# Releasing the adjacency buffer in two parts before the low transposes, and moving the degree matmuls among the first weight transposes

A Trainium2 kernel in raw Bass, reviewed for correctness before it was run.

## The reference

~~~python
import numpy as np
import jax
import jax.numpy as jnp
def _softmax(x, axis=-1):
    return jax.nn.softmax(x, axis=axis)
def _gelu(x):
    return jax.nn.gelu(x, approximate=True)
def _silu(x):
    return jax.nn.silu(x)
def _sigmoid(x):
    return jax.nn.sigmoid(x)
def _layernorm(x, axis=-1, eps=1e-05):
    m = jnp.mean(x, axis=axis, keepdims=True)
    v = jnp.var(x, axis=axis, keepdims=True)
    return (x - m) / jnp.sqrt(v + eps)
def _scatter_add(tgt, idx, src, axis=0):
    return tgt.at[idx].add(src)
def _segment_sum(src, seg, n):
    return jax.ops.segment_sum(src, seg, n)
kernel_name = 'mk_gps_d1_gnn_r8_0c7856'
def setup_inputs(seed: int=0):
    np.random.seed(seed)
    _w = jnp.asarray
    def _rec_inputs():
        import jax
        import jax.numpy as jnp
        _gk = jax.random.key(seed)
        x = -0.0003019 + 1 * jax.random.normal(jax.random.fold_in(_gk, 1), (1250, 1024), jnp.float32)
        src = jax.random.randint(jax.random.fold_in(_gk, 2), (40000,), 0, 1250, jnp.int32)
        dst = jnp.minimum((1250 * jax.random.uniform(jax.random.fold_in(_gk, 3), (40000,)) ** 2.0).astype(jnp.int32), 9999)
        _o = jnp.argsort(dst, stable=True)
        src = src[_o]
        dst = dst[_o]
        return (x, src, dst)
    x, src, dst = _rec_inputs()
    def _L0_gnn_setup():
        import jax, jax.numpy as jnp
        import numpy as np
        N = 2500
        E = 40000
        D_IN = 1024
        D_OUT = 1024
        key = jax.random.key(seed)
        k1, k2, k3, k4 = jax.random.split(key, 4)
        x = jax.random.normal(k1, (N, D_IN), dtype=jnp.float32)
        edge_index = jax.random.randint(k2, (2, E), 0, N, dtype=jnp.int64)
        W = jax.random.normal(k3, (D_OUT, D_IN), dtype=jnp.float32) * (1.0 / np.sqrt(D_IN))
        b = jax.random.normal(k4, (D_OUT,), dtype=jnp.float32) * 0.01
        return {'x': x, 'edge_index': edge_index, 'W': W, 'b': b}
    _L0_gnn_all = _L0_gnn_setup()
    _L0_gnn_in = {k: v for k, v in _L0_gnn_all.items() if k in ('W', 'b')}
    del _L0_gnn_all
    def _L0_mix_setup():
        import jax, jax.numpy as jnp
        import numpy as np
        B, N, C, H = (4, 1024, 1024, 16)
        D = C // H
        key = jax.random.key(seed)
        k1, k2, k3 = jax.random.split(key, 3)
        scale_in = 1.0 / np.sqrt(C)
        return {'x': jax.random.normal(k1, (B, N, C), dtype=jnp.float32), 'w_qkv': jax.random.normal(k2, (C, 3 * C), dtype=jnp.float32) * scale_in, 'b_qkv': jnp.zeros((3 * C,), dtype=jnp.float32), 'w_proj': jax.random.normal(k3, (C, C), dtype=jnp.float32) * scale_in, 'b_proj': jnp.zeros((C,), dtype=jnp.float32)}
    _L0_mix_all = _L0_mix_setup()
    _L0_mix_in = {k: v for k, v in _L0_mix_all.items() if k in ('w_qkv', 'b_qkv', 'w_proj', 'b_proj')}
    del _L0_mix_all
    def _L0_ffn_setup():
        import jax, jax.numpy as jnp
        import numpy as np
        BLOCK = 32
        W_BITS = 4
        ACT_BITS = 16
        def act_qdq(x):
            qmax = 2.0 ** (ACT_BITS - 1) - 1.0
            scale = jnp.maximum(jnp.max(jnp.abs(x)) / qmax, 1e-12)
            return jnp.clip(jnp.round(x / scale), -qmax - 1.0, qmax) * scale
        def fixed_qdq_u16(x):
            scale = 1.0 / 65536.0
            return jnp.clip(jnp.round(x / scale), 0.0, 65535.0) * scale
        def lpbq_dequant(w):
            O, I = w.shape
            qmax = 2.0 ** (W_BITS - 1) - 1.0
            wb = w.reshape(O, I // BLOCK, BLOCK)
            s = jnp.maximum(jnp.max(jnp.abs(wb), axis=-1, keepdims=True) / qmax, 1e-12)
            wq = jnp.clip(jnp.round(wb / s), -qmax - 1.0, qmax) * s
            return wq.reshape(O, I)
        key = jax.random.key(seed)
        k1, k2, k3, k4 = jax.random.split(key, 4)
        B, S, H, I = (2, 512, 1024, 384)
        x = jax.random.normal(k1, (B, S, H), jnp.float32)
        w_gate = jax.random.normal(k2, (I, H), jnp.float32) * 0.02
        w_up = jax.random.normal(k3, (I, H), jnp.float32) * 0.02
        w_down = jax.random.normal(k4, (H, I), jnp.float32) * 0.02
        return {'x': x, 'w_gate': w_gate, 'w_up': w_up, 'w_down': w_down}
    _L0_ffn_all = _L0_ffn_setup()
    _L0_ffn_in = {k: v for k, v in _L0_ffn_all.items() if k in ('w_gate', 'w_up', 'w_down')}
    del _L0_ffn_all
    return {'x': x, 'src': src, 'dst': dst, 'L0_gnn_W': _L0_gnn_in['W'], 'L0_gnn_b': _L0_gnn_in['b'], 'L0_mix_w_qkv': _L0_mix_in['w_qkv'], 'L0_mix_b_qkv': _L0_mix_in['b_qkv'], 'L0_mix_w_proj': _L0_mix_in['w_proj'], 'L0_mix_b_proj': _L0_mix_in['b_proj'], 'L0_ffn_w_gate': _L0_ffn_in['w_gate'], 'L0_ffn_w_up': _L0_ffn_in['w_up'], 'L0_ffn_w_down': _L0_ffn_in['w_down']}
def reference(x, src, dst, L0_gnn_W, L0_gnn_b, L0_mix_w_qkv, L0_mix_b_qkv, L0_mix_w_proj, L0_mix_b_proj, L0_ffn_w_gate, L0_ffn_w_up, L0_ffn_w_down):
    import jax
    import jax.numpy as jnp
    def _L0_gnn_ref(x, edge_index, W, b):
        import jax, jax.numpy as jnp
        import numpy as np
        N = 2500
        E = 40000
        D_IN = 1024
        D_OUT = 1024
        num_nodes = x.shape[0]
        self_idx = jnp.arange(num_nodes, dtype=edge_index.dtype)
        ei = jnp.concatenate([edge_index, jnp.stack([self_idx, self_idx], axis=0)], axis=1)
        row, col = (ei[0], ei[1])
        h = jnp.einsum('nd,od->no', x, W) + b
        deg = jnp.zeros((num_nodes,), dtype=h.dtype).at[row].add(1.0)
        deg_inv_sqrt = deg ** (-0.5)
        norm = deg_inv_sqrt[row] * deg_inv_sqrt[col]
        msg = norm[:, None] * h[col]
        out = jax.ops.segment_sum(msg, row, num_segments=num_nodes)
        return out
    def _L0_mix_ref(x, w_qkv, b_qkv, w_proj, b_proj):
        import jax, jax.numpy as jnp
        import numpy as np
        B, N, C, H = (4, 1024, 1024, 16)
        D = C // H
        Bx, Nx, Cx = x.shape
        qkv = x @ w_qkv + b_qkv
        qkv = qkv.reshape(Bx, Nx, 3, H, D)
        qkv = jnp.transpose(qkv, (2, 0, 3, 1, 4))
        q, k, v = (qkv[0], qkv[1], qkv[2])
        q = jax.nn.elu(q) + 1.0
        k = jax.nn.elu(k) + 1.0
        kv = jnp.einsum('bhnd,bhne->bhde', k, v)
        out = jnp.einsum('bhnd,bhde->bhne', q, kv)
        z = 1.0 / (jnp.einsum('bhnd,bhd->bhn', q, k.sum(axis=2)) + 1e-08)
        out = out * z[..., None]
        out = jnp.transpose(out, (0, 2, 1, 3)).reshape(Bx, Nx, Cx)
        out = out @ w_proj + b_proj
        return out
    def _L0_ffn_ref(x, w_gate, w_up, w_down):
        import jax, jax.numpy as jnp
        import numpy as np
        BLOCK = 32
        W_BITS = 4
        ACT_BITS = 16
        def act_qdq(x):
            qmax = 2.0 ** (ACT_BITS - 1) - 1.0
            scale = jnp.maximum(jnp.max(jnp.abs(x)) / qmax, 1e-12)
            return jnp.clip(jnp.round(x / scale), -qmax - 1.0, qmax) * scale
        def fixed_qdq_u16(x):
            scale = 1.0 / 65536.0
            return jnp.clip(jnp.round(x / scale), 0.0, 65535.0) * scale
        def lpbq_dequant(w):
            O, I = w.shape
            qmax = 2.0 ** (W_BITS - 1) - 1.0
            wb = w.reshape(O, I // BLOCK, BLOCK)
            s = jnp.maximum(jnp.max(jnp.abs(wb), axis=-1, keepdims=True) / qmax, 1e-12)
            wq = jnp.clip(jnp.round(wb / s), -qmax - 1.0, qmax) * s
            return wq.reshape(O, I)
        x = act_qdq(x)
        up = act_qdq(x @ lpbq_dequant(w_up).T)
        gate = act_qdq(x @ lpbq_dequant(w_gate).T)
        sig = fixed_qdq_u16(jax.nn.sigmoid(gate))
        gate = act_qdq(gate * sig)
        o = act_qdq(gate * up)
        return o @ lpbq_dequant(w_down).T
    edge_index = jnp.stack([src, dst])
    xn = _layernorm(x, axis=-1)
    x = x + _L0_gnn_ref(xn, edge_index, L0_gnn_W, L0_gnn_b) + _L0_mix_ref(xn[None], L0_mix_w_qkv, L0_mix_b_qkv, L0_mix_w_proj, L0_mix_b_proj)[0]
    x = x + _L0_ffn_ref(_layernorm(x, axis=-1)[None], L0_ffn_w_gate, L0_ffn_w_up, L0_ffn_w_down)[0]
    return x
_drawn_inputs = setup_inputs
def setup_inputs(seed=0):
    import zlib
    import numpy as np
    out = dict(_drawn_inputs(seed))
    spreads = {'L0_mix_b_qkv': (0.0, 0.1), 'L0_mix_b_proj': (0.0, 0.1)}
    factors = {'L0_gnn_b': 6.066}
    for name, (base, spread) in spreads.items():
        noise = np.random.default_rng([zlib.crc32(name.encode()), seed]).standard_normal(out[name].shape)
        drawn = base * np.exp(spread * noise) if base else spread * noise
        out[name] = jnp.asarray(drawn.astype(out[name].dtype))
    for name, factor in factors.items():
        out[name] = (out[name] * factor).astype(out[name].dtype)
    return out
~~~

## The kernel before

This version passed the check below.

Parts that the change does not touch are left out, as marked.

~~~python
from contextlib import ExitStack
import concourse.bass as bass
from concourse import mybir
F32 = mybir.dt.float32
F32R = mybir.dt.float32r
F16 = mybir.dt.float16
BF16 = mybir.dt.bfloat16
I32 = mybir.dt.int32
ALU = mybir.AluOpType
ACT = mybir.ActivationFunctionType
AX = mybir.AxisListType
ds = bass.ds
MAGIC = 1.5 * 2.0 ** 23
QMAX = 32767.0
WMAX = 7.0
FLOOR = 1e-12
def gps_layer(nc, x, src, dst, w_gnn, b_gnn, w_qkv, b_qkv, w_proj, b_proj, w_gate, w_up, w_down, out):
    N, D = x.shape
    P = 125
    T = N // P
    KD = D // 128
    E = src.shape[0]
    Q = 4
    G = E // (P * Q)
    HC = 512
    NH, HD = 16, 64
    HK = HC // 2
    NPAIR = NH // 2
    I = w_up.shape[0]
    KI = I // 128
    CW = 418
    CS = (N - CW) // 2
    NC = 3
    BLK = 32
    NB = D // BLK
    AW = [(0, 417), (417, 417), (834, 416)]
    assert T * P == N and G * Q * P == E and G <= 128 and CS * 2 + CW == N and CS % 2 == 0
    top = [(nc.sbuf_base + 31) // 32 * 32]
    def size(shape, dt):
        width = 2 if dt in (F16, BF16) else 4
        for n in shape[1:]:
            width *= n
# ... lines 43 to 46 left out
    def place(name, shape, dt, at=None):
        return nc.alloc_sbuf_tensor_at(name, shape, dt, offset=region(size(shape, dt)) if at is None else at)
    def pack(at, end, *tensors):
        made = []
# ... lines 51 to 55 left out
    RX = region(T * D * 4)
    R1 = region(T * D * 4)
    R2 = region(T * D * 4)
    RA = region(size([P, T, N], F32))
    RW = region(2 * KD * HC * 4)
    end = top[0]
    Q1 = R2 + 2 * KD * N * 4
    X = place("X", [P, T, D], F32, RX)
    xn = place("xn", [P, T, D], F32, R1)
    (Ei, Ef) = pack(R2, RA,
        ("Ei", [G, 2, Q * P], I32), ("Ef", [G, 2, Q * P], F32))
    Ac = place("Ac", [P, T, N], F32, RA)
    (S1H, D1H, iota16, eT, gp1, rev, ov, ovt, zrow, zerob) = pack(RW, end,
        ("S1H", [P, Q, N], BF16), ("D1H", [P, Q, 128], BF16),
        ("iota16", [P, N], F16), ("eT", [P, G, 2, Q], F32),
        ("gp1", [T, G], F32), ("rev", [T, G], F32), ("ov", [T, G], F32), ("ovt", [T, G], F32),
        ("zrow", [P, 418], BF16), ("zerob", [P, 128], BF16))
    (xTh, xTl, RK, L) = pack(R2, RW,
        ("xTh", [128, KD, N], F32R), ("xTl", [128, KD, N], F32R),
        ("RK", [128, 2, 2, HC], F32),
        ("L", [128, NPAIR // 2, 128], F32))
    (WAh, WAl) = pack(RW, end, ("WAh", [128, KD, HC], F32R), ("WAl", [128, KD, HC], F32R))
    (WBh, WBl, hst) = pack(R1, R2, ("WBh", [128, KD, HC], F32R), ("WBl", [128, KD, HC], F32R),
        ("hst", [P, 4, HC], F32))
    WS = [(WAh, WAl), (WBh, WBl)]
    (wr, bg, fr, FSh, FSl, Dacc) = pack(RX, R1,
        ("wr", [128, 2, D], F32),
        ("bg", [P, D], F32),
        ("fr", [128, 2, D], F32),
        ("FSh", [128, KD, 128], F32R), ("FSl", [128, KD, 128], F32R),
        ("Dacc", [P, N], F32))
    KV = place("KV", [P, T, HC], F32, RX)
    (tmp, bkv) = pack(R1 - (2 * D + 4 * HK) * 4, R1,
        ("tmp", [P, 4, HK], F32),
        ("bkv", [P, 2 * D], F32))
    (Q0h, Q0l) = pack(RX, R1, ("Q0h", [128, NPAIR // 2, N], F32R), ("Q0l", [128, NPAIR // 2, N], F32R))
    (Q1h, Q1l) = pack(R1, R2, ("Q1h", [128, NPAIR // 2, N], F32R), ("Q1l", [128, NPAIR // 2, N], F32R))
    QS = [(Q0h, Q0l), (Q1h, Q1l)]
    (Q0u, Q0v) = pack(RX, R1, ("Q0u", [128, NPAIR // 2, N], F32), ("Q0v", [128, NPAIR // 2, N], F32))
    (Q1u, Q1v) = pack(R1, R2, ("Q1u", [128, NPAIR // 2, N], F32), ("Q1v", [128, NPAIR // 2, N], F32))
    QF = [(Q0u, Q0v), (Q1u, Q1v)]
    (MBh, MBl, xs, bp) = pack(R2, RA, ("MBh", [128, NPAIR, HC], F32R), ("MBl", [128, NPAIR, HC], F32R),
        ("xs", [P, 3, HC], F32), ("bp", [P, HC], F32))
    MS = [(place("MAh", [128, NPAIR, HC], F32R, RW), place("MAl", [128, NPAIR, HC], F32R, RW + KD * HC * 4)), (MBh, MBl)]
    Ar = place("Ar", [P, T, N], F32R, RA)
    X1 = place("X1", [P, T, D], F32, R2)
    HS = [pack(r, r + T * D * 4, (f"hs{n}h", [P, T, HC], F32R), (f"hs{n}l", [P, T, HC], F32R)) for n, r in enumerate((RX, R1))]
    hr = place("hr", [P, 8, HC], F32, RW)
    x2 = place("x2", [P, 2, D], F32, end - 2 * D * 4)
    x2T = place("x2T", [128, KD, N], F32, RX)
    xqh = place("xqh", [128, KD, N], F32R, RA)
    xql = place("xql", [128, KD, N], F32R, R1)
    (Wuh, Wul) = pack(RW, end - 2 * D * 4, ("Wuh", [128, KD, I], F32R), ("Wul", [128, KD, I], F32R))
    (Wgh, Wgl, up) = pack(RX, R1, ("Wgh", [128, KD, I], F32R), ("Wgl", [128, KD, I], F32R), ("up", [128, KI, N], F32))
    (gate, sig) = pack(RW, end, ("gate", [128, KI, N], F32), ("sig", [128, KI, N], F32))
    (oh, ol) = pack(RA, RW, ("oh", [128, KI, N], F32R), ("ol", [128, KI, N], F32R))
    (Wdh, Wdl) = pack(R1, R2, ("Wdh", [128, KI, D], F32R), ("Wdl", [128, KI, D], F32R))
    ident = place("ident", [128, 128], F32)
    KVB = place("KVB", [128, NPAIR, 128], F32)
    mask = place("mask", [128, 128], F32)
    ones = place("ones", [128, 2], F32)
    b8 = place("b8", [KD, 128], F32, R2 + 16384)
    bq = place("bq", [128, KD], F32)
    ksum = place("ksum", [128, NPAIR], F32)
    U = place("U", [T, T], F32, R2 + 17408)
    tb = place("tb", [T, 2], F32)
    cmm = place("cmm", [G, 2], F32)
    tl = place("tl", [T, 8], F32)
    bnd = place("bnd", [1, 3 * T + 2], I32)
    small = place("small", [128, 170], F32)
    bst = place("bst", [P, 2, 6], F32)
    bag = place("bag", [P, 2], F32)
    wmx = place("wmx", [128, 2, 2, NB], F32)
    assert top[0] <= nc.sbuf_usable_end, (top[0], nc.sbuf_usable_end)
    A_d = nc.dram_tensor("A_d", [N, N], F32, kind="Internal").ap()
    h_d = nc.dram_tensor("h_d", [N, D], F32, kind="Internal").ap()
    y_d = nc.dram_tensor("y_d", [N, D], F32, kind="Internal").ap()
    W_d = nc.dram_tensor("W_d", [3, 2, 128, 3 * D], F32, kind="Internal").ap()
    s1 = small[0:P, 0:T]; negm = small[0:P, T:2 * T]; s2 = small[0:P, 2 * T:3 * T]
    rstd = small[0:P, 3 * T:4 * T]; nmr = small[0:P, 4 * T:5 * T]
    deg = small[0:P, 5 * T:6 * T]; dis = small[0:P, 6 * T:7 * T]
    mhalf = small[0:P, 7 * T:8 * T]
    var2 = small[0:P, 8 * T:9 * T]; rstd2 = small[0:P, 9 * T:10 * T]
    nmr2 = small[0:P, 10 * T:11 * T]; m2 = small[0:P, 11 * T:12 * T]
    amax = small[:, 120:140]
    gmax = small[:, 140:150]
    sc = small[:, 150:170]
    CONSTS = 18
    GJ = 8
    FJ = 9
    AFTER = dict(zip((0, 1, 3, 4, 5, 7, 8, 10, 11, 12, 14, 15, 16), range(4, GJ + FJ)))
    QUANT = dict(zip((0, 2, 4, 6, 7, 9, 10, 12, 13), range(GJ, GJ + FJ)))
    SPLIT0 = {9: 0, 13: 1, 17: 2, 18: 3}
    SCALED = (7, 9)
    NQ = 2 * NC * 4
    PIECE = [(0, CW), (CW, CS), (CW + CS, CS)]
    def weight_tile(n):
        if n < GJ:
            b, loads = n % 2, n // 2 + 1
        else:
            b = (2, 3, 0, 1)[(n - GJ) % 4]
            loads = (n - GJ) // 4 + 1 + (GJ // 2 if b < 2 else 0)
        return (wr, fr)[b // 2][:, b % 2, :], b, 16 * loads
    ctx = ExitStack()
    with ctx:
        bank = [ctx.enter_context(nc.psum_tensor(f"bank{i}", [128, 512], F32)) for i in range(8)]
        def sem(name):
            return ctx.enter_context(nc.semaphore(name))
        s_consts = sem("consts")
        s_ld_e = sem("ld_e")
        s_ld_x = sem("ld_x")
        s_ld_bq = sem("ld_bq")
        s_ef = sem("ef")
        s_cmm_ready = sem("cmm_ready")
        s_e_tr = sem("e_tr")
        s_eT_ready = sem("eT_ready")
        s_rng_mm = sem("rng_mm")
        s_rng_ready = sem("rng_ready")
        s_row_mm = sem("row_mm")
        s_bnd_ready = sem("bnd_ready")
        s_oh_ready = sem("oh_ready")
        s_oh_free = sem("oh_free")
        s_a_mm = sem("a_mm")
        s_a_ev = sem("a_ev")
        s_self_loops = sem("self_loops")
        s_d_acc = sem("d_acc")
        s_a_st = sem("a_st")
        s_deg_mm = sem("deg_mm")
        s_deg_cp = sem("deg_cp")
        s_dmax = sem("dmax")
        s_dmax_all = sem("dmax_all")
        s_flag = sem("flag")
        s_dis_ready = sem("dis_ready")
        s_sum1 = sem("sum1")
        s_mean1 = sem("mean1")
        s_sum2 = sem("sum2")
        s_rstd_ready = sem("rstd_ready")
        s_xn_ready = sem("xn_ready")
        s_tr_mm = sem("tr_mm")
        s_tr_hi = sem("tr_hi")
        s_tr_lo = sem("tr_lo")
        s_ld_j0 = sem("ld_j0")
        s_ld_j1 = sem("ld_j1")
        s_ld_j2 = sem("ld_j2")
        s_ld_j3 = sem("ld_j3")
        s_ld_bg = sem("ld_bg")
        s_wt_mm = sem("wt_mm")
        s_wt_hi = sem("wt_hi")
        s_wt_lo = sem("wt_lo")
        s_f_st = sem("f_st")
        s_h_mm = sem("h_mm")
        s_h_b = sem("h_b")
        s_hst0 = sem("hst0")
        s_hst1 = sem("hst1")
        s_hst2 = sem("hst2")
        s_hst3 = sem("hst3")
        s_fq = sem("fq")
        s_f_ready = sem("f_ready")
# ... lines 214 to 311 left out
        def _(sp):
# ... lines 313 to 317 left out
            sp.dma_start(X[:], x.rearrange("(t p) d -> p t d", p=P)).then_inc(s_ld_x, 16)
            def piece(n):
                c, kp = divmod(n, 4)
                if n >= 2 and n - 2 < 24:
                    sp.wait_ge(s_sp_lo, n - 1)
                elif n >= 2:
                    sp.wait_ge(s_m_mm, 2 * (n - 2 - 24 + 1))
                for half in range(2):
                    if c < 4:
                        w = wk[:, 2 * kp:2 * kp + 2, D * (1 + half) + HK * c:D * (1 + half) + HK * (c + 1)]
                    else:
                        c0 = HC * (c % 2) + HK * half
                        w = (wk if c < 6 else wp)[:, 2 * kp:2 * kp + 2, c0:c0 + HK]
                    sp.dma_start(RK[:, n % 2, :, HK * half:HK * (half + 1)], w).then_inc(s_ld_k[n % 2], 16)
            sp.wait_ge(s_xn_ready, T)
            sp.dma_start(bg[:], b_gnn.partition_broadcast(P)).then_inc(s_ld_bg, 16)
            down = w_down.rearrange("(p a) i -> p (a i)", p=128)
            for n in range(GJ + FJ):
                f = n - GJ
                to, b, _loads = weight_tile(n)
                if f < 0:
                    rows = w_gnn[128 * n:128 * (n + 1), :]
                elif f < 3:
                    rows = down[:, D * f:D * (f + 1)]
                else:
                    w, a = divmod(f - 3, KI)
                    rows = (w_gate, w_up)[w][128 * a:128 * (a + 1), :]
                if n == 2:
                    for t in range(T):
                        sp.wait_ge(s_self_loops, t + 1)
                        sp.dma_start(A_d[P * t:P * (t + 1), :], Ac[:, t, :]).then_inc(s_a_st, 16)
                if 2 <= n < GJ:
                    sp.wait_ge(s_wt_mm, 2 * (n - 1))
                elif f in (2, 3) or f >= 4:
                    sp.wait_ge(s_wt_mm, 2 * (n - 3))
                sp.dma_start(to, rows).then_inc(s_ld_j[b], 16)
                if f == 3:
                    sp.wait_ge(s_a_st, 16 * T)
                    piece(0)
                    piece(1)
                    sp.wait_ge(s_deg_mm, 1)
                    sp.dma_start(bkv[:], b_qkv[D:3 * D].partition_broadcast(P)).then_inc(s_ld_bk, 16)
                if f in (7, 8):
                    piece(f - 5)
            for n in range(4, 28):
                piece(n)
            xt = x.rearrange("(t p) d -> t p d", p=P)
            yt = y_d.rearrange("(t p) d -> t p d", p=P)
            ht = h_d.rearrange("(t p) d -> t p d", p=P)
            sp.wait_ge(s_q_mm, NQ)
            sp.dma_start(bp[:], b_proj[cols(0)].partition_broadcast(P)).then_inc(s_ld_bp, 16)
            for i in range(3):
                sp.dma_start(xs[:, i, :], xt[i][:, cols(0)]).then_inc(s_xs[i], 16)
            for n in range(28, 32):
                piece(n)
            def gnn_features(n):
                if n >= 8:
                    sp.wait_ge(s_hs_lo, n - 7)
                sp.dma_start(hr[:, n % 8, :], ht[n % T][:, cols(n // T)]).then_inc(s_hr[n % 8], 16)
            for i in range(3, 2 * T):
                if i == T:
                    sp.wait_ge(s_m_mm, 2 * NPAIR)
                    sp.dma_start(Ar[:].bitcast(F32), A_d.rearrange("(t p) n -> p t n", p=P)).then_inc(s_ld_a, 16)
                    sp.wait_ge(s_p_ev, T)
                    sp.dma_start(bp[:], b_proj[cols(1)].partition_broadcast(P)).then_inc(s_ld_bp, 16)
                if i == T + 4:
                    sp.wait_ge(s_p_mm, T)
                    for n in range(4):
# ... lines 386 to 416 left out
        def _(pool):
# ... lines 418 to 422 left out
            const(pool.memset(U[:], 1.0))
            const(pool.memset(ones[:], 1.0))
            const(pool.memset(small[:], 0.0))
            const(pool.memset(KVB[:], 0.0))
            const(pool.memset(zrow[:], 0.0))
            const(pool.memset(zerob[:], 0.0))
            const(pool.iota(iota16[:], pattern=[[1, N]], base=0, channel_multiplier=0, allow_small_or_imprecise_dtypes=True))
            const(pool.iota(gp1[:], pattern=[[1, G]], base=1, channel_multiplier=0, allow_small_or_imprecise_dtypes=True))
            const(pool.iota(rev[:], pattern=[[-1, G]], base=G, channel_multiplier=0, allow_small_or_imprecise_dtypes=True))
            const(pool.iota(tb[:, 0:1], pattern=[[0, 1]], base=0, channel_multiplier=P, allow_small_or_imprecise_dtypes=True))
            const(pool.iota(tb[:, 1:2], pattern=[[0, 1]], base=P - 1, channel_multiplier=P, allow_small_or_imprecise_dtypes=True))
            pool.wait_ge(s_consts, 13)
            const(pool.affine_select(out=ident[:], in_=ident[:], compare_op=ALU.not_equal, fill=1.0, base=0, pattern=[[-1, 128]], channel_multiplier=1))
# ... lines 436 to 449 left out
            pool.wait_ge(s_xn_ready, T)
            pool.memset(Dacc[:], 0.0).then_inc(s_d_acc, 1)
            with pool.Fori(0, T) as t:
                pool.wait_ge(s_a_ev, t + 3)
                own = Ac[:, ds(t, 1), ds(P * t, P)].rearrange("p a n -> p (a n)")
                pool.tensor_tensor(own, own, ident[0:P, 0:P], ALU.add).then_inc(s_self_loops, 1)
                pool.wait_ge(s_self_loops, t + 1)
                pool.wait_ge(s_d_acc, t + 1)
                pool.tensor_tensor(Dacc[:], Dacc[:], Ac[:, ds(t, 1), :].rearrange("p a n -> p (a n)"), ALU.add).then_inc(s_d_acc, 1)
            pool.wait_ge(s_deg_cp, 2)
            pool.tensor_tensor(dis, deg, mhalf, ALU.pow).then_inc(s_dis_ready, 1)
# ... lines 461 to 463 left out
            for i in range(2 * T):
# ... lines 465 to 467 left out
                if n >= GJ:
# ... lines 469 to 471 left out
                    for part, t in enumerate((FSh, FSl)):
                        if f < 3:
                            to = W_d[0, part][:, D * f:D * (f + 1)].rearrange("p (k n) -> p k n", n=128)
                        else:
                            w, a = divmod(f - 3, KI)
                            to = W_d[1 + w, part].rearrange("p (k n) -> p k n", n=I)[:, :, 128 * a:128 * (a + 1)]
# ... lines 478 to 667 left out
        def _(dve):
# ... lines 669 to 676 left out
            for i in range(2):
                dve.tensor_copy(eT[:, :, i, :], bank[6 + i][0:P, 0:Q * G].rearrange("p (q g) -> p g q", q=Q)).then_inc(s_eT_ready, 1)
            dve.tensor_copy(bq[:], bank[7][:, Q * G:Q * G + KD]).then_inc(s_deg_cp, 1)
            dve.wait_ge(s_rng_mm, 1)
            dve.tensor_scalar(ovt[:], bank[0][0:T, 0:G], tb[:, 1:2], None, ALU.is_le).then_inc(s_rng_ready, 1)
# ... lines 682 to 692 left out
            dve.tensor_scalar(tl[:, 3:4], tl[:, 2:3], float(G - 2), None, ALU.min).then_inc(s_rng_ready, 1)
            dve.wait_ge(s_rng_ready, 8)
            dve.tensor_scalar(tl[:, 4:5], tl[:, 3:4], 2.0, None, ALU.add).then_inc(s_rng_ready, 1)
            dve.wait_ge(s_rng_ready, 9)
            dve.tensor_tensor(tl[:, 5:6], tl[:, 1:2], tl[:, 4:5], ALU.max).then_inc(s_rng_ready, 1)
            dve.wait_ge(s_rng_ready, 10)
            dve.tensor_tensor(tl[:, 6:7], tl[:, 5:6], tl[:, 3:4], ALU.subtract).then_inc(s_rng_ready, 1)
            dve.wait_ge(s_row_mm, 1)
            dve.tensor_copy(ovt[0:1, 0:3 * T], bank[2][0:1, 0:3 * T]).then_inc(s_rng_ready, 1)
            dve.wait_ge(s_rng_ready, 12)
            dve.tensor_tensor(ov[0:1, 0:T], ovt[0:1, 0:T], ovt[0:1, T:2 * T], ALU.subtract).then_inc(s_rng_ready, 1)
            dve.tensor_copy(bnd[0:1, T:3 * T], ovt[0:1, T:3 * T]).then_inc(s_bnd_ready, 1)
            dve.wait_ge(s_rng_ready, 13)
            dve.tensor_scalar(bnd[0:1, 0:T], ov[0:1, 0:T], float(G), None, ALU.add).then_inc(s_bnd_ready, 1)
            dve.wait_ge(s_bnd_ready, 2)
            dve.sem_inc(s_oh_free, Q)
            dve.sem_inc(s_a_ev, 2)
            dve.sem_inc(s_kvt_a, 4)
            dve.sem_inc(s_kvt_d, 2)
            dve.wait_ge(s_eT_ready, 2)
            with dve.Fori(0, T) as t:
                first = dve.value_load(bnd[0:1, ds(t, 1)], min_val=0, max_val=2 * G)
                begin = dve.value_load(bnd[0:1, ds(t + T, 1)], min_val=0, max_val=G * T)
                last = dve.value_load(bnd[0:1, ds(t + 2 * T, 1)], min_val=2, max_val=G * T)
                with dve.Fori(begin, last) as step:
                    g = dve.snap(nc.s_assert_within(step + first - G, 0, G - 1, skip_runtime_bounds_check_because='the steps of a tile take groups from its first to its last'))
                    for q in range(Q):
                        dve.wait_ge(s_oh_free, step * Q + q + 1)
                        dve.tensor_scalar(D1H[:, q, 0:P], iota16[:, ds(t * P, P)], eT[:, ds(g, 1), 0, q], None, ALU.is_equal)
                        dve.tensor_scalar(S1H[:, q, :], iota16[:], eT[:, ds(g, 1), 1, q], None, ALU.is_equal).then_inc(s_oh_ready, 1)
            dve.wait_ge(s_a_st, 16 * T)
            n = 0
            for k in range(KD):
                for a in range(0, T, 4):
                    w = P * min(4, T - a)
                    dve.wait_ge(s_tr_hi, n + 1)
                    dve.tensor_tensor(xTl[:, k, P * a:P * a + w], bank[(6 + n) % 8][:, 0:w], f32(xTh[:, k, P * a:P * a + w]), ALU.subtract).then_inc(s_tr_lo, 1)
                    n += 1
            dve.wait_ge(s_deg_mm, 1)
            dve.tensor_copy(deg, bank[0][0:P, 0:T]).then_inc(s_deg_cp, 1)
            dve.wait_ge(s_deg_cp, 2)
            dve.tensor_reduce(gmax[0:P, 9:10], deg, AX.X, ALU.max).then_inc(s_dmax, 1)
            cq = [0]
            def link(i):
                cq[0] += 1
                i.then_inc(s_fq, 1)
                dve.wait_ge(s_fq, cq[0])
            def quantise_weight(n):
                w, b, loads = weight_tile(n)
                w3 = w.rearrange("p (b e) -> p b e", e=BLK)
                scales = wmx[:, n % 2, 0, :]
                inverse = wmx[:, n % 2, 1, :]
                dve.wait_ge(s_ld_j[b], loads)
                if n >= GJ + 2:
                    dve.wait_ge(s_f_ready, n - GJ - 1)
                link(dve.tensor_reduce(scales, w3, AX.X, ALU.max, apply_absolute_value=True))
                link(dve.tensor_scalar(scales, scales, 1.0 / WMAX, FLOOR, ALU.mult, ALU.max))
                link(dve.reciprocal(inverse, scales))
                link(dve.tensor_tensor(w3, w3, inverse.unsqueeze(2).to_broadcast([128, NB, BLK]), ALU.mult))
                link(dve.tensor_scalar(w, w, MAGIC, MAGIC, ALU.add, ALU.subtract))
                link(dve.tensor_scalar(w, w, WMAX, -WMAX - 1.0, ALU.min, ALU.max))
            def low(n):
                for u in (2 * n, 2 * n + 1):
# ... lines 756 to 758 left out
                    if n < GJ:
                        h, a = divmod(n, 4)
                        at = (slice(0, 128), slice(b, b + 4), slice(128 * a, 128 * (a + 1)))
                        dve.tensor_tensor(WS[1 - h][1][at], ps, f32(WS[1 - h][0][at]), ALU.subtract).then_inc(s_wt_lo, 1)
                    else:
                        if u % 2 == 0 and n > GJ:
                            dve.wait_ge(s_f_st, 32 * (n - GJ))
# ... lines 766 to 867 left out
            for i in range(2 * T):
# ... lines 869 to 875 left out
                if h == 1:
# ... lines 877 to 886 left out
                    if t >= 1:
                        dve.wait_ge(s_x2_ready, t)
                        dve.tensor_reduce(amax[0:P, t - 1:t], x2[0:P, (t - 1) % 2, :], AX.X, ALU.max, apply_absolute_value=True).then_inc(s_x2_max, 1)
            dve.wait_ge(s_x2_ready, T)
            dve.tensor_reduce(amax[0:P, T - 1:T], x2[0:P, (T - 1) % 2, :], AX.X, ALU.max, apply_absolute_value=True).then_inc(s_x2_max, 1)
            dve.wait_ge(s_x2_max, T)
            cc = [0]
# ... lines 894 to 924 left out
            def maximum(t, i):
                sweep(lambda c, at: dve.tensor_reduce(amax[:, c:c + 1], t[:, :, at], AX.XY, ALU.max, apply_absolute_value=True))
                dve.wait_ge(s_sweep, NC * passes[0])
                dve.tensor_reduce(amax[:, 10 + i:11 + i], amax[:, 0:NC], AX.X, ALU.max).then_inc(s_am2, 1)
                dve.wait_ge(s_am2, i + 1)
            for c, (a, w) in enumerate(PIECE):
                dve.wait_ge(s_u_ev, KI * (c + 1))
                dve.tensor_reduce(amax[:, c:c + 1], up[:, :, a:a + w], AX.XY, ALU.max, apply_absolute_value=True).then_inc(s_sweep, 1)
            passes[0] = 1
            dve.wait_ge(s_sweep, NC)
# ... lines 935 to 940 left out
            for c, (a, w) in enumerate(PIECE):
                dve.wait_ge(s_u_ev, KI * (NC + c + 1))
                dve.tensor_reduce(amax[:, c:c + 1], gate[:, :, a:a + w], AX.XY, ALU.max, apply_absolute_value=True).then_inc(s_sweep, 1)
            passes[0] += 1
            dve.wait_ge(s_sweep, NC * passes[0])
# ... lines 946 to 948 left out
            def to_integers(scale, n, finish):
                for c, (a, w) in enumerate(PIECE):
                    v = gate[:, :, a:a + w]
                    if c == 0:
                        dve.tensor_scalar(v, v, scale, MAGIC, ALU.mult, ALU.add).then_inc(s_gate_i, 1)
                        dve.wait_ge(s_gate_i, 4 * n + 1)
                    else:
                        dve.wait_ge(s_gate_r, 2 * n + c)
                    dve.tensor_scalar(v, v, MAGIC + QMAX, MAGIC, ALU.min, ALU.subtract).then_inc(s_gate_i, 1)
# ... lines 958 to 988 left out
            for t in range(T):
                for h in range(2):
                    n = 2 * t + h
                    at = X1[:, t, :].rearrange("r (p a) -> r a p", a=KD)[:, 4 * h:4 * h + 4, :]
                    dve.wait_ge(s_dn_mm, n + 1)
                    dve.scalar_tensor_tensor(out=at, in0=bank[n % 8][0:P, :].rearrange("r (a p) -> r a p", a=4), scalar=sc[0:P, 8:9], in1=at, op0=ALU.mult, op1=ALU.add).then_inc(s_dn_ev, 1)
        @block.tensor
        def _(pe):
# ... lines 997 to 1001 left out
            pe.wait_ge(s_ld_bq, 16)
            pe.transpose(bank[7][:, Q * G:Q * G + KD], b8[:], ident[0:KD, 0:KD]).then_inc(s_e_tr, 1)
            pe.wait_ge(s_cmm_ready, 2)
            for i in range(2):
                m = pe.matmul(bank[i][0:T, 0:G], cmm[:, i:i + 1].to_broadcast([G, T]), ident[0:G, 0:G], start=True, stop=True)
            m.then_inc(s_rng_mm, 1)
            pe.wait_ge(s_rng_ready, 11)
            pe.matmul(bank[2][0:1, 0:T], tl[:, 3:4], ident[0:T, 0:T], start=True, stop=True)
            pe.matmul(bank[2][0:1, T:2 * T], tl[:, 6:7], U[:], start=True, stop=True)
            pe.matmul(bank[2][0:1, 2 * T:3 * T], tl[:, 6:7], U[:], start=True, stop=False)
            pe.matmul(bank[2][0:1, 2 * T:3 * T], tl[:, 6:7], ident[0:T, 0:T], start=False, stop=True).then_inc(s_row_mm, 1)
            pe.wait_ge(s_bnd_ready, 2)
            with pe.Fori(0, T // 2) as tt:
                for par in range(2):
# ... lines 1016 to 1019 left out
                    for b, (a, w) in enumerate(AW):
                        pe.matmul(bank[3 * par + b][0:P, 0:w], zerob[:, 0:P], zrow[:, 0:w], start=True, stop=False, skip_group_check=True)
                    with pe.Fori(begin, last) as step:
                        for q in range(Q):
                            pe.wait_ge(s_oh_ready, step * Q + q + 1)
                            for b, (a, w) in enumerate(AW):
                                m = pe.matmul(bank[3 * par + b][0:P, 0:w], D1H[:, q, 0:P], S1H[:, q, a:a + w], start=False, stop=False, skip_group_check=True)
                            m.then_inc(s_oh_free, 1)
                    for b, (a, w) in enumerate(AW):
                        m = pe.matmul(bank[3 * par + b][0:P, 0:2], zerob[:, 0:P], zrow[:, 0:2], start=False, stop=True, skip_group_check=True)
                    m.then_inc(s_a_mm, 1)
            def product(to, terms, count, more=False, begun=False):
                last = -1 if more else len(terms) * count - 1
                n = 0
                for k in range(count):
                    for left, right in terms:
                        m = pe.matmul(to, left(k), right(k), start=(n == 0 and not begun), stop=(n == last))
                        n += 1
                return m
            pe.wait_ge(s_xn_ready, T)
            n = 0
            for k in range(KD):
                for a in range(0, T, 4):
                    if n in (2, 5):
                        pe.wait_ge(s_a_ev, T + 1 + n // 5)
                    if n >= 8:
                        pe.wait_ge(s_tr_lo, n - 7)
                    for t in range(a, min(a + 4, T)):
                        m = pe.transpose(bank[(6 + n) % 8][:, P * (t - a):P * (t - a + 1)], xn[:, t, 128 * k:128 * (k + 1)], ident[0:P, 0:P])
                    m.then_inc(s_tr_mm, 1)
                    n += 1
            pe.wait_ge(s_tr_lo, n)
            pe.wait_ge(s_d_acc, T + 1)
            for t in range(T):
                m = pe.matmul(bank[0][0:P, t:t + 1], Dacc[:, P * t:P * (t + 1)], ones[0:P, 0:1], start=True, stop=True)
            m.then_inc(s_deg_mm, 1)
            def transposed_weights(n):
                rows, b, loads = weight_tile(n)
                if n < GJ:
                    pe.wait_ge(s_ld_j[b], loads)
                else:
                    pe.wait_ge(s_f_ready, n - GJ + 1)
                for u in (2 * n, 2 * n + 1):
                    if u >= 4:
                        pe.wait_ge(s_wt_lo, u - 3)
                    for q in range(4):
                        b = 4 * (u % 2) + q
                        m = pe.transpose(bank[4 + u % 4][:, 128 * q:128 * (q + 1)], rows[:, 128 * b:128 * (b + 1)], ident[:])
                    m.then_inc(s_wt_mm, 1)
            for n in range(4):
                transposed_weights(n)
            pe.wait_ge(s_deg_cp, 2)
            for i in range(2 * T):
                h, t = divmod(i, T)
                if t == 0:
                    pe.wait_ge(s_wt_lo, 8 * (h + 1))
                if i >= 4:
                    pe.wait_ge(s_h_b, i - 3)
                Wh, Wl = WS[1 - h]
                product(bank[i % 4][0:P, :], (
                    (lambda k: xTh[:, k, P * t:P * (t + 1)], lambda k: Wh[:, k, :]),
                    (lambda k: xTh[:, k, P * t:P * (t + 1)], lambda k: Wl[:, k, :]),
                    (lambda k: xTl[:, k, P * t:P * (t + 1)], lambda k: Wh[:, k, :])), KD).then_inc(s_h_mm, 1)
                if i in AFTER:
                    transposed_weights(AFTER[i])
            pe.wait_ge(s_wt_lo, 2 * (GJ + FJ))
            def kv_tiles(j, tiles):
                Wh, Wl = WS[1 - j % 2]
                for t in tiles:
                    pe.wait_ge(s_sp_lo, j * 4 + 4)
                    pe.wait_ge(s_kv_free, j * T + t + 1)
                    product(bank[t % 5][0:P, :], (
                        (lambda k: xTh[:, k, P * t:P * (t + 1)], lambda k: Wh[:, k, :]),
                        (lambda k: xTh[:, k, P * t:P * (t + 1)], lambda k: Wl[:, k, :]),
                        (lambda k: xTl[:, k, P * t:P * (t + 1)], lambda k: Wh[:, k, :])), KD).then_inc(s_kv_mm, 1)
            def kv_products(j):
                pe.wait_ge(s_kv_ready, (j + 1) * T + 2)
                pe.wait_ge(s_kvt_a, j * 4 + 4)
                pe.wait_ge(s_kvt_d, j * 2 + 2)
                for pr in range(2):
                    for t in range(T):
                        pe.matmul(bank[5 + pr][:, 0:128], KV[:, t, HK + 128 * pr:HK + 128 * (pr + 1)], KV[:, t, 128 * pr:128 * (pr + 1)], start=(t == 0), stop=(t == T - 1))
                    for t in range(T):
                        m = pe.matmul(bank[5 + pr][:, 128:129], KV[:, t, 128 * pr:128 * (pr + 1)], ones[0:P, 0:1], start=(t == 0), stop=(t == T - 1))
                m.then_inc(s_kvt_mm, 1)
            def query_tile(i):
# ... lines 1106 to 1111 left out
                product(bank[m][:, 0:CW], (
                    (lambda k: Wh[:, k, 128 * m:128 * (m + 1)], lambda k: xTh[:, k, CS * c:CS * c + CW]),
                    (lambda k: Wh[:, k, 128 * m:128 * (m + 1)], lambda k: xTl[:, k, CS * c:CS * c + CW]),
                    (lambda k: Wl[:, k, 128 * m:128 * (m + 1)], lambda k: xTh[:, k, CS * c:CS * c + CW])), KD).then_inc(s_q_mm, 1)
            kv_tiles(0, range(2))
            for j in range(4):
                kv_tiles(j, range(2, T))
                if j < 3:
                    kv_tiles(j + 1, range(2))
                else:
                    pe.wait_ge(s_kv_free, 4 * T + 2)
                    query_tile(0)
                    query_tile(1)
                kv_products(j)
            def denominators(i):
# ... lines 1127 to 1130 left out
                if i >= 2:
                    pe.wait_ge(s_q_dp, i - 1)
                pe.matmul(bank[4 + i % 2][:, o:CW], L[:, m, :], QF[half][0][:, m, CS * c + o:CS * c + CW], start=True, stop=True).then_inc(s_q_den, 1)
            query_tile(2)
            pe.wait_ge(s_kvt_d, 10)
# ... lines 1136 to 1142 left out
            def matrix(i):
                h, p = divmod(i, NPAIR)
                n = 24 + i // 2
                if i < 4:
                    pe.wait_ge(s_q_r, NQ - 3 + i)
                else:
                    pe.wait_ge(s_m_lo, i - 3)
                if i % 2 == 0:
                    pe.wait_ge(s_ld_k[n % 2], 32 * (n // 2 + 1))
                pe.matmul(bank[i % 4][:, :], KVB[:, p, :], RK[:, n % 2, p % 2, :], start=True, stop=True).then_inc(s_m_mm, 1)
            for i in range(3):
                matrix(i)
# ... lines 1155 to 1205 left out
            for g in range(2):
                Wh, Wl = ((Wuh, Wul), (Wgh, Wgl))[g]
                pe.wait_ge((s_ld_wu, s_ld_wg)[g], 32)
                for c in range(NC):
# ... lines 1210 to 1216 left out
                    for i in range(KI):
                        n = (g * NC + c) * KI + i
                        if n >= 8:
                            pe.wait_ge(s_u_ev, n - 7)
                        product(bank[n % 8][:, 0:CW], high(i), KD, more=True)
                    if g == 0:
                        pe.wait_ge(s_xq_lo, 2 * (c + 1))
                    for i in range(KI):
                        n = (g * NC + c) * KI + i
                        product(bank[n % 8][:, 0:CW], low(i), KD, begun=True).then_inc(s_u_mm, 1)
            pe.wait_ge(s_ld_wd, 32)
            pe.wait_ge(s_u_ev, 2 * KI * NC)
            Wh, Wl = [w[:].rearrange("p k n -> p (k n)").rearrange("p (a b n) -> p a b n", b=KI, n=128) for w in (Wdh, Wdl)]
            for t0 in range(0, T, 2):
# ... lines 1231 to 1233 left out
                for t, h in four:
# ... lines 1235 to 1237 left out
                    product(bank[i % 8][0:P, :], (
                        (lambda k: oh[:, k, P * t:P * (t + 1)], lambda k: Wh[:, 4 * h:4 * h + 4, k, :]),
                        (lambda k: oh[:, k, P * t:P * (t + 1)], lambda k: Wl[:, 4 * h:4 * h + 4, k, :])), KI, more=True)
                pe.wait_ge(s_o_lo, reach)
                for t, h in four:
                    i = 2 * t + h
                    product(bank[i % 8][0:P, :], (
                        (lambda k: ol[:, k, P * t:P * (t + 1)], lambda k: Wh[:, 4 * h:4 * h + 4, k, :]),), KI, begun=True).then_inc(s_dn_mm, 1)
_INS = ["x", "src", "dst", "L0_gnn_W", "L0_gnn_b", "L0_mix_w_qkv", "L0_mix_b_qkv", "L0_mix_w_proj", "L0_mix_b_proj",
        "L0_ffn_w_gate", "L0_ffn_w_up", "L0_ffn_w_down"]
def kernel(**inputs):
# ... lines 1249 to 1254 left out
    for name in _INS:
        a = _np.ascontiguousarray(inputs[name])
        arrays[f"in_{name}"] = a
        args.append(nc.dram_tensor(f"in_{name}", a.shape, _mybir.dt.from_np(a.dtype), kind="ExternalInput").ap())
    out = nc.dram_tensor("out_x", inputs["x"].shape, _mybir.dt.float32, kind="ExternalOutput").ap()
# ... lines 1260 to 1263 left out
~~~

## The change

The low half of the transposed features, `xTl`, lies over only part of the adjacency tiles in `Ac`. The change computes that number of tiles as `TL` and counts their stores on `s_a_st`, with the rest on a new semaphore `s_a_st2`. VectorE can then start on `xTl` once the overlapped tiles are stored and added into `Dacc`, without waiting for the last stores. On TensorE the first two weight transposes now run before the wait on `Dacc`, so the engine has work while GpSimd finishes the degree sums.

~~~diff
--- before.py
+++ after.py
@@ -145,8 +145,9 @@
     FJ = 9
     AFTER = dict(zip((0, 1, 3, 4, 5, 7, 8, 10, 11, 12, 14, 15, 16), range(4, GJ + FJ)))
     QUANT = dict(zip((0, 2, 4, 6, 7, 9, 10, 12, 13), range(GJ, GJ + FJ)))
     SPLIT0 = {9: 0, 13: 1, 17: 2, 18: 3}
+    TL = -(-(R2 + 2 * KD * N * 4 - RA) // (N * 4))
     SCALED = (7, 9)
     NQ = 2 * NC * 4
     PIECE = [(0, CW), (CW, CS), (CW + CS, CS)]
     def weight_tile(n):
@@ -179,8 +180,9 @@
         s_a_ev = sem("a_ev")
         s_self_loops = sem("self_loops")
         s_d_acc = sem("d_acc")
         s_a_st = sem("a_st")
+        s_a_st2 = sem("a_st2")
         s_deg_mm = sem("deg_mm")
         s_deg_cp = sem("deg_cp")
         s_dmax = sem("dmax")
         s_dmax_all = sem("dmax_all")
@@ -344,16 +346,17 @@
                     rows = (w_gate, w_up)[w][128 * a:128 * (a + 1), :]
                 if n == 2:
                     for t in range(T):
                         sp.wait_ge(s_self_loops, t + 1)
-                        sp.dma_start(A_d[P * t:P * (t + 1), :], Ac[:, t, :]).then_inc(s_a_st, 16)
+                        sp.dma_start(A_d[P * t:P * (t + 1), :], Ac[:, t, :]).then_inc(s_a_st if t < TL else s_a_st2, 16)
                 if 2 <= n < GJ:
                     sp.wait_ge(s_wt_mm, 2 * (n - 1))
                 elif f in (2, 3) or f >= 4:
                     sp.wait_ge(s_wt_mm, 2 * (n - 3))
                 sp.dma_start(to, rows).then_inc(s_ld_j[b], 16)
                 if f == 3:
-                    sp.wait_ge(s_a_st, 16 * T)
+                    sp.wait_ge(s_a_st, 16 * TL)
+                    sp.wait_ge(s_a_st2, 16 * (T - TL))
                     piece(0)
                     piece(1)
                     sp.wait_ge(s_deg_mm, 1)
                     sp.dma_start(bkv[:], b_qkv[D:3 * D].partition_broadcast(P)).then_inc(s_ld_bk, 16)
@@ -719,9 +722,10 @@
                     for q in range(Q):
                         dve.wait_ge(s_oh_free, step * Q + q + 1)
                         dve.tensor_scalar(D1H[:, q, 0:P], iota16[:, ds(t * P, P)], eT[:, ds(g, 1), 0, q], None, ALU.is_equal)
                         dve.tensor_scalar(S1H[:, q, :], iota16[:], eT[:, ds(g, 1), 1, q], None, ALU.is_equal).then_inc(s_oh_ready, 1)
-            dve.wait_ge(s_a_st, 16 * T)
+            dve.wait_ge(s_a_st, 16 * TL)
+            dve.wait_ge(s_d_acc, TL + 1)
             n = 0
             for k in range(KD):
                 for a in range(0, T, 4):
                     w = P * min(4, T - a)
@@ -1047,13 +1051,8 @@
                     for t in range(a, min(a + 4, T)):
                         m = pe.transpose(bank[(6 + n) % 8][:, P * (t - a):P * (t - a + 1)], xn[:, t, 128 * k:128 * (k + 1)], ident[0:P, 0:P])
                     m.then_inc(s_tr_mm, 1)
                     n += 1
-            pe.wait_ge(s_tr_lo, n)
-            pe.wait_ge(s_d_acc, T + 1)
-            for t in range(T):
-                m = pe.matmul(bank[0][0:P, t:t + 1], Dacc[:, P * t:P * (t + 1)], ones[0:P, 0:1], start=True, stop=True)
-            m.then_inc(s_deg_mm, 1)
             def transposed_weights(n):
                 rows, b, loads = weight_tile(n)
                 if n < GJ:
                     pe.wait_ge(s_ld_j[b], loads)
@@ -1065,10 +1064,17 @@
                     for q in range(4):
                         b = 4 * (u % 2) + q
                         m = pe.transpose(bank[4 + u % 4][:, 128 * q:128 * (q + 1)], rows[:, 128 * b:128 * (b + 1)], ident[:])
                     m.then_inc(s_wt_mm, 1)
-            for n in range(4):
-                transposed_weights(n)
+            pe.wait_ge(s_tr_lo, 3 * KD)
+            transposed_weights(0)
+            transposed_weights(1)
+            pe.wait_ge(s_d_acc, T + 1)
+            for t in range(T):
+                m = pe.matmul(bank[0][0:P, t:t + 1], Dacc[:, P * t:P * (t + 1)], ones[0:P, 0:1], start=True, stop=True)
+            m.then_inc(s_deg_mm, 1)
+            transposed_weights(2)
+            transposed_weights(3)
             pe.wait_ge(s_deg_cp, 2)
             for i in range(2 * T):
                 h, t = divmod(i, T)
                 if t == 0:
~~~

## The check

The check is the build for the chip, then a run in the instruction-level simulator with its race detector on. The run must end, and the outputs must be finite and agree with the reference within bounds. The ways it can end:

A. it passes
B. a data race: two accesses to the same memory (SBUF, PSUM or DRAM) that nothing orders, a PSUM bank conflict among them
C. a semaphore race: a wait that different increments can meet, or an increment or clear that is not ordered with a wait and can change what the wait sees
D. deadlock or hang: instructions wait on each other for ever, whether the build finds the cycle, the simulator stops, or the run times out
E. NaN or inf turns up in an output or on the way
F. wrong values: finite, but they differ from the reference by more than the check allows
G. a read of memory that was never written or still holds another tile's data, or an access out of bounds
H. the build refuses the kernel: no space, an operand or instruction that the hardware rules do not allow, or a check of the builder such as low-precision accumulation
I. the chip stops the program with an error

## The review, before the run

**Overlap of `xTl` and `Ac` (largest risk).** `R2` is 40960 bytes, so `RA = R2 + 40960`. `xTh` fills `R2 .. R2+40000`, and `xTl` fills `R2+40000 .. R2+80000`, which is `RA-960 .. RA+39040`. A tile of `Ac` is 1250*4 = 5000 bytes. `TL = ceil(39040/5000) = 8`. The last row of `xTl`, k=7, ends inside tile 7, so tiles 8 and 9 (`RA+40000` on) are untouched.

**Readers of tiles 0..7 against the `xTl` writes.**
- DMA stores: `dve.wait_ge(s_a_st, 16 * TL)` asks for 128. Only the eight stores with `t < TL` increment that semaphore, so 128 means all eight are complete. Stores 8 and 9 count on `s_a_st2` and cannot fill it early.
- GpSimd adds: the memset of `Dacc` gives 1 and each add gives 1, chained by `pool.wait_ge(s_d_acc, t + 1)`. The value `TL + 1` = 9 means the add of tile 7 is done. This wait is needed, because the old order came indirectly from the later self loops.
- ScalarE evictions and the self-loop adds precede the stores through `s_a_ev` and `s_self_loops`.

**Tiles 8 and 9 against `RK` and `L`.** `RK` covers `RA+39040 .. RA+47232`, so `piece(0)` and `piece(1)` overwrite parts of tiles 7, 8 and 9. SP first waits for both store semaphores, 128 and 32. The add of tile 9 is covered too: at `f == 3` SP waits for `s_wt_mm` of 16, so `transposed_weights(7)` is done. TensorE reaches that only after `pe.wait_ge(s_d_acc, T + 1)`. `L` follows the key/value work, which depends on `RK`. `A_d` is reloaded into `Ar` by SP after the same two waits.

**TensorE order and deadlock.** VectorE waits for `s_deg_mm` before it can do any `low(n)`. Tiles 0 and 1 use u = 0..3, which skip `pe.wait_ge(s_wt_lo, u - 3)`. They need only `s_ld_j0` and `s_ld_j1` at 16, and SP issues those loads before it enters the store loop at `n == 2`. The degree matmuls come next, and u = 4 first needs `s_wt_lo`. No cycle forms. Moving a third tile ahead would have made one.

**PSUM banks.** `pe.wait_ge(s_tr_lo, 3 * KD)` is 24, equal to 8 trips of k times 3 groups, so every reader of the feature transposes has finished. Weight transposes take banks 4 to 7 and the degree takes bank 0. The first feature product reuses bank 0 after `s_deg_cp` reaches 2, as before.

**Other reused memory.**
- `WBh` and `WBl` replace `xn` in `R1`. Their writers follow `s_wt_mm`, which comes after every read of `xn` in TensorE order.
- `Dacc` is at `RX+28672 .. RX+33672` and `bkv` starts at `RX+32768`. Its load still waits for `s_deg_mm`.
- Rows of `xTh` from n = 8 on may now be written earlier. Beneath them lie `b8` and `U`, which TensorE read much earlier in its own order.
- A second load of `wr[:, 0]` waits for `s_wt_mm` of 2, so it cannot overwrite tile 0 or blur the first `s_ld_j0` wait.

**GpSimd's runtime slices.** Adds and self loops on tiles 8 and 9 can now run beside `xTl` writes, on different bytes. The old version already left the add of tile 9 unordered against `xTl` and passed, so resolved addresses are evidently compared.

**Numerics.** Operands and accumulation order do not change.

**Least trust.** The ScalarE block is not shown. A wait there for `s_a_st` at `16 * T` would now hang at 128. ScalarE writes `xTh`, which lies outside `Ac`, so it has no visible reason for such a wait. One extra semaphore is a small build risk.

Chances: A 89, B 4, C 1, D 3, E 0.5, F 1, G 0.5, H 0.8, I 0.2.

Forecast: A

## The result

The version passed the check.

## An earlier try

An earlier version of this change failed with a data race:

~~~text
RaceCondition: Single-core race (core 0)
WRITE(xTl_65) without proper synchronization with prior op READ(Ac_53) which is Pool instruction #43, but this WRITE is only synchronized with Pool instructions through #42.
Prior Instruction I-466 :  PL TensorTensor out=[dt.float32@Dacc_78_set:[[1250, 125], [1, 1250]]] in=[dt.float32@Dacc_78_set:[[1250, 125], [1, 1250]], dt.float32@Ac_53_set:R[Pool_tmp_469][[12500, 125], [1, 1250]]] op=AluOpType.add  update:S[d_acc]++1
Current Instruction I-1820 : DVE TensorTensor wait:S[tr_hi]>=22 out=[dt.float32r@xTl_65_set+8750:[[10000, 128], [1, 500]]] in=[dt.float32@bank3_set:[[512, 128], [1, 500]], dt.float32@xTh_64_set+8750:[[10000, 128], [1, 500]]] op=AluOpType.subtract  update:S[tr_lo]++1
~~~

From that version to this one:

~~~diff
--- before.py
+++ after.py
@@ -718,18 +718,19 @@
                 begin = dve.value_load(bnd[0:1, ds(t + T, 1)], min_val=0, max_val=G * T)
                 last = dve.value_load(bnd[0:1, ds(t + 2 * T, 1)], min_val=2, max_val=G * T)
                 with dve.Fori(begin, last) as step:
                     g = dve.snap(nc.s_assert_within(step + first - G, 0, G - 1, skip_runtime_bounds_check_because='the steps of a tile take groups from its first to its last'))
                     for q in range(Q):
                         dve.wait_ge(s_oh_free, step * Q + q + 1)
                         dve.tensor_scalar(D1H[:, q, 0:P], iota16[:, ds(t * P, P)], eT[:, ds(g, 1), 0, q], None, ALU.is_equal)
                         dve.tensor_scalar(S1H[:, q, :], iota16[:], eT[:, ds(g, 1), 1, q], None, ALU.is_equal).then_inc(s_oh_ready, 1)
             dve.wait_ge(s_a_st, 16 * TL)
+            dve.wait_ge(s_d_acc, TL + 1)
             n = 0
             for k in range(KD):
                 for a in range(0, T, 4):
                     w = P * min(4, T - a)
                     dve.wait_ge(s_tr_hi, n + 1)
                     dve.tensor_tensor(xTl[:, k, P * a:P * a + w], bank[(6 + n) % 8][:, 0:w], f32(xTh[:, k, P * a:P * a + w]), ALU.subtract).then_inc(s_tr_lo, 1)
                     n += 1
             dve.wait_ge(s_deg_mm, 1)
             dve.tensor_copy(deg, bank[0][0:P, 0:T]).then_inc(s_deg_cp, 1)
~~~

## Which parts matter

Each of these was run through the same check:

- the change without its part at lines 348 to 348 (from `sp.dma_start(A_d[P * t:P * (t + 1), :], Ac[:, t, :]).then_inc(s_a_st, `) of the kernel before: failed with a semaphore race ("SemaphoreRace: DVE (I-1778) waits for semaphore $118 a_st >= 128, which can be met by SP (I-146) (incremented it to 16), SP (I-148) (incremented it to 32), SP (I-150) (incremented it to 48), SP (I-152) (incremented it to 64), SP (I-154) (incremented it to 80), SP (I-156) (incremented it to 96), SP (I-158) (incremented it to 112), SP (I-160) (incremented it to 128) and also by SP (I-148) (incremented it to 32), SP (I-150) (incremented it to 48), SP (I-152) (incremented it to 64), SP (I-154) (incremented it to 80), SP (I-156) (incremented it to 96), SP (I-")
- the change without its part at lines 355 to 355 (from `sp.wait_ge(s_a_st, 16 * T)`) of the kernel before: deadlocked ("DeadlockException: Deadlock detected! / simulate(): machine quiescent with 7 timeline(s) still parked — deadlock: /   core 0 I-184: parked on SemWait { wait: SyncWait { sync_type: semaphore, id: 118, ant_name: Some("a_st"), wait_mode: sem_ge_imm, wait_value: Some(160), wait_reg: None }, receive_overhead_ns: 0 }")
- the change without its part at lines 1051 to 1070 (from `pe.wait_ge(s_tr_lo, n)`) of the kernel before: passed the check

## Why

**Which tiles lie under `xTl`.** `TL` is computed from the layout. `R2 + 2 * KD * N * 4 - RA` is 80000 - 40960 = 39040 bytes, and a tile of `Ac` takes 5000, so the rounded-up quotient is 8. `xTl` ends 960 bytes before tile 8. Rounding down would give 7 and leave tile 7 unprotected while the k = 7 row of `xTl` overwrites most of it (not run).

**Stores of tiles 0 to 7 against `xTl`.** These stores read `Ac`. `dve.wait_ge(s_a_st, 16 * TL)` asks for 128, and eight stores raise `s_a_st` by exactly 128, so only all eight together meet it. The run that left all ten stores on `s_a_st` ended in a semaphore race: the wait for 128 could be met by a set that starts with the second store. A lower threshold on the old semaphore was therefore not enough, and the separate `s_a_st2` is what makes it exact.

**Adds into `Dacc` against `xTl`.** GpSimd also reads each tile, after its self loop. In GpSimd's code the self loop of tile t comes first and the add of tile t follows. The store of tile 7 waits only for that self loop, so the store's completion says nothing about the add behind it.

The earlier try lacked `dve.wait_ge(s_d_acc, TL + 1)` and failed there. Its racing write waits for `tr_hi` of 22, so n = 21 = 3 * 7, which is k = 7, a = 0. The offset 8750 = 7 * 1250 agrees. That write covers `RA+34040` to `RA+36040`. It is the first write to reach tile 7, which begins at `RA+35000`.

The value 9 counts the memset and the adds of tiles 0 to 7. Waiting for `TL` would stop at the add of tile 6 and leave the same gap (not run).

Before the change, the wait for 160 implied the self loop of tile 9, which follows the add of tile 7 on GpSimd. Lowering the store count removed that indirect order.

**`RK` over tiles 7, 8 and 9.** SP issues all ten stores at `n == 2`. Later, at `f == 3`, it waits for 128 on `s_a_st` and 32 on `s_a_st2` before `piece(0)`. With the old wait for 160 kept, the run deadlocked. The cause lies in SP's code alone, though other timelines were parked as well: every store counted on `s_a_st` stands earlier in SP's code, and they sum to 128.

The adds of tiles 8 and 9 are ordered through TensorE. At `f == 3` SP has waited for `s_wt_mm` of 16, so `transposed_weights(7)` is done, and in TensorE's code that stands after `pe.wait_ge(s_d_acc, T + 1)`.

**TensorE order.** The run with the old TensorE order passed, so the move is not needed for correctness.

It closes no cycle because tiles 0 and 1 need only loads that SP issues before its store loop, and use u = 0 to 3, which skip the wait on `s_wt_lo`. A third tile ahead of the degree matmuls would close a cycle (not run). TensorE would wait on `s_wt_lo` for VectorE's `low`, which follows `dve.wait_ge(s_deg_mm, 1)`. The matmul that raises `s_deg_mm` would stand behind TensorE's wait.

`3 * KD` is 24, the count that `n` held before. Degree uses bank 0 and the weight transposes use banks 4 to 7.

**Not settled.** No run removed the `s_a_st2` wait alone, and no run gives timings.

## On a chip

The pass leaves open whether the earlier `xTl` work and the moved transposes save any time; no timing or chip run is shown. For correctness, eight stores in flight share `s_a_st`. The Trainium skill's page "DMA: Bandwidth & Descriptors" says an intermediate count does not tell which bytes have landed, and the code waits for the full total of those eight.

## The review in hindsight

The forecast was right. The deciding step was "The value `TL + 1` = 9 means the add of tile 7 is done. This wait is needed, because the old order came indirectly from the later self loops." The earlier try lacked exactly that wait and raced on the add.

The review's remark that stores 8 and 9 "cannot fill it early" was borne out by the semaphore race in the run with one shared semaphore. Its warning that a remaining wait at `16 * T` "would now hang at 128" matches the deadlock run, there on SP.

The inference that resolved addresses are compared, drawn from the old version's pass, also fits. The earlier try raced at the first write that touches tile 7, although the read used a register offset.

It might have added that the TensorE reordering is not needed for correctness, which a run showed.

## What to carry to other kernels

When a wait is lowered or narrowed, list every reader of the reused bytes, and check whether the old wait ordered some of them only through later instructions of the same engine. A store that waits for one step of an engine says nothing about that engine's next read of the same tile. When only some of a group of DMAs in flight together must finish, give them their own semaphore and wait for its full total, then update every other wait that counted on the old total.
